# A change to a kernel

A Trainium2 kernel in raw Bass. Each change is traced through the code before it is run; then its result is given, and at the end why.

## The inputs

From the reference program:

~~~python
kernel_name = 'mk_hybrid_d1_jaxref_r4_0a09bd'
~~~

The reference program's inputs, by name, type and shape:

~~~text
L0_attn_a_sequence: float32 [1, 4096, 256]
L0_attn_a_A: float32 [256, 16]
L0_attn_a_W_B: float32 [16, 256]
L0_attn_a_b_B: float32 [16]
L0_attn_a_W_C: float32 [16, 256]
L0_attn_a_b_C: float32 [16]
L0_attn_a_W_Delta: float32 [1, 256]
L0_attn_a_b_Delta: float32 [1]
L0_attn_a_bias_Delta: float32 [1]
L0_attn_b_Wq: float32 [256, 256]
L0_attn_b_bq: float32 [256]
L0_attn_b_Wk: float32 [256, 256]
L0_attn_b_bk: float32 [256]
L0_attn_b_Wv: float32 [256, 256]
L0_attn_b_bv: float32 [256]
L0_attn_b_Wo: float32 [256, 256]
L0_attn_b_bo: float32 [256]
L0_ffn_theta: float32 [256, 256]
L0_ffn_phi: float32 [256, 256]
L0_ffn_theta_noise: float32 [256, 256]
L0_ffn_phi_noise: float32 [256, 256]
~~~

## The kernel

This version passes the check below. Parts that the changes do not touch are left out, as marked.

~~~python
from contextlib import ExitStack
import numpy as np
import concourse.bass as bass
from concourse import mybir
F32 = mybir.dt.float32
BF16 = mybir.dt.bfloat16
ACT = mybir.ActivationFunctionType
ALU = mybir.AluOpType
AXX = mybir.AxisListType.X
P = 128
S = 4096
D = 256
DH = D // P
NT = S // P
TPC = 4
CH = TPC * P
NC = S // CH
# ... lines 18 to 22 left out
NSC = S // SC
# ... lines 24 to 26 left out
H = 16
DK = D // H
EPS = 1e-5
NPART = 3
Q_SLOTS = (0, 0, 1, 1, 0, 2)
K_SLOTS = (0, 1, 0, 1, 2, 0)
Q_TWIN, K_TWIN = Q_SLOTS[:4], K_SLOTS[:4]
LANE = DK * len(Q_TWIN)
KR = DK * len(Q_SLOTS)
KM = KR + NPART
SCALE = 0.25
# ... lines 38 to 54 stand in the diff
ROUND = 1.5 * 2 ** 23
PI_IN = 3.1415925
class Chain:
    def __init__(self, eng, done, base=0):
        self.eng, self.done, self.base, self.n = eng, done, base, 0
    def link(self, ins):
# ... lines 61 to 65 left out
def make_sems(nc, ctx, stage, names):
    return [ctx.enter_context(nc.semaphore(f"{stage}_{n}")) for n in names.split()]
# ... lines 68 to 76 left out
def aggregate_stats(nc, mem, done):
    for t in range(NT):
        last = nc.vector.bn_aggr(mem.mv[:, t, :], mem.six[:, t, :])
    last.then_inc(done, 1)
def norm_and_project(nc, mem, io):
    with ExitStack() as ctx:
        def sb(name, shape, dt):
            return ctx.enter_context(nc.sbuf_tensor(name, shape, dt))
# ... lines 85 to 91 left out
        std = sb("np_std", [P, NT, 1], F32)
# ... lines 93 to 95 left out
        tp = ctx.enter_context(nc.psum_tensor("np_tp", [P, DH, CH], F32))
        pb = ctx.enter_context(nc.psum_tensor("np_proj", [P, 2, 3, CH], F32))
        (loaded, consts, pool_step, gather_step, sums_done, stats_done, std_ready, rstd_ready, xn_ready, t_ready, xnt_ready,
         hi_ready, rest_ready, mid_ready, lo_ready, proj_ready, proj_read, neg_ready, exp_ready, ln_ready, bias_ready,
         soft_added, angles_loaded, angle_step, table_step) = make_sems(
            nc, ctx, "np", "loaded consts poolstep gatherstep sums stats std rstd xn t xnt hi rest mid lo proj projread neg "
            "exp ln bias softadded anglesloaded anglestep tablestep")
        x_loaded = make_sems(nc, ctx, "np", " ".join(f"x{i}" for i in range(NC)))
        def tiles(i):
            return slice(i * TPC, (i + 1) * TPC)
        def cols(i):
            return slice(i * CH, (i + 1) * CH)
        def quarter(q):
            return slice(q * SC, (q + 1) * SC)
        with nc.Block() as block:
            @block.sync
            def _(sp):
                xv = io.x.rearrange("a (t p) d -> (a p) t d", p=P)
                for i in range(NC):
# ... lines 115 to 123 left out
            def _(pool):
# ... lines 125 to 145 left out
                def what_hi_leaves(i):
# ... lines 147 to 149 left out
                    nc.gpsimd.tensor_tensor(rest[:, i % 2], xnt[:, i % 2], mem.xp[:, 0, :, cols(i)],
                                            ALU.subtract).then_inc(rest_ready, 1)
                for i in range(NC):
                    what_hi_leaves(i)
            @block.vector
            def _(dve):
# ... lines 156 to 175 left out
                def low(i):
                    dve.wait_ge(mid_ready, i + 1)
                    nc.vector.tensor_tensor(mem.xp[:, 2, :, cols(i)], rest[:, i % 2], mem.xp[:, 1, :, cols(i)],
# ... lines 179 to 183 left out
                def softplus(q):
                    dve.wait_ge(ln_ready, q + 1)
                    z = mem.delta[:, quarter(q)]
                    nc.vector.scalar_tensor_tensor(z, z, 0.0, mem.soft[:, q, :], ALU.max, ALU.add).then_inc(soft_added, 1)
                def gather_weights():
                    steps = Chain(dve, gather_step)
                    dve.wait_ge(loaded, 48)
                    nc.vector.tensor_tensor(bias[:, 2:3], bias[:, 2:3], bias[:, 3:4], ALU.add).then_inc(bias_ready, 1)
# ... lines 192 to 200 left out
                def angles():
                    dve.wait_ge(angles_loaded, 64)
                    angle.link(nc.vector.tensor_tensor(ang, ang, noise[:], ALU.add))
                    angle.link(nc.vector.tensor_scalar(turns[:], ang, 1 / TWO_PI, None, ALU.mult))
                    angle.link(nc.vector.tensor_scalar(turns[:, :, 0, :], turns[:, :, 0, :], 0.25, None, ALU.add))
                    angle.link(nc.vector.tensor_scalar(turns[:], turns[:], ROUND, None, ALU.add))
                    angle.link(nc.vector.tensor_scalar(turns[:], turns[:], -ROUND, None, ALU.add))
                def in_range():
                    for c in (C1, C2, C3):
                        angle.link(nc.vector.scalar_tensor_tensor(ang, turns[:], -c, ang, ALU.mult, ALU.add))
                    angle.link(nc.vector.tensor_scalar(ang[:, :, 0, :], ang[:, :, 0, :], np.pi / 2, None, ALU.add))
# ... lines 212 to 219 left out
                for i in range(NC):
                    if i + 2 < NC:
                        normalise(i + 2)
                    if i + 4 < NC:
# ... lines 224 to 238 left out
            def _(act):
# ... lines 240 to 243 left out
                def copy_turned(i):
# ... lines 245 to 248 left out
                    nc.scalar.activation(xnt[:, i % 2], tp[:], ACT.Copy).then_inc(xnt_ready, 1)
                def high(i):
                    act.wait_ge(xnt_ready, i + 1)
                    nc.scalar.activation(mem.xp[:, 0, :, cols(i)], xnt[:, i % 2], ACT.Copy).then_inc(hi_ready, 1)
                def middle(i):
                    act.wait_ge(rest_ready, i + 1)
                    nc.scalar.activation(mem.xp[:, 1, :, cols(i)], rest[:, i % 2], ACT.Copy).then_inc(mid_ready, 1)
# ... lines 256 to 318 left out
def selective_scan(nc, mem):
    with ExitStack() as ctx:
        def sb(name, shape, dt):
            return ctx.enter_context(nc.sbuf_tensor(name, shape, dt))
# ... lines 323 to 332 left out
        (xr_ready, w_done, decay_ready, less_ready, u_even, u_odd, scan_done, carry_saved, hc_done, y_done, y_copied, y_turned,
         x_added, exp_ready, ln_ready, soft_added) = make_sems(
            nc, ctx, "ss", "xr w decay less ueven uodd scan carry hc y ycopied yturned xadded exp ln softadded")
        LATE = NSC - 2
        with nc.Block() as block:
            @block.tensor
            def _(pe):
                def spread_x(c, j, n, turned=0):
                    if later(n):
                        pe.wait_ge(w_done, n)
                    if later(turned):
                        pe.wait_ge(x_added, turned)
# ... lines 345 to 357 left out
                def chunk(c, first, last_chunk):
                    for j in range(NJ):
# ... lines 360 to 371 left out
                        for b in range(SC // CH):
                            last = nc.tensor.matmul(
                                yb[32 * g:32 * g + 32, b * CH:(b + 1) * CH], mem.gather[:, j, :],
                                hc[:, j % 2, b * CH:(b + 1) * CH], start=(r == 0), stop=(r == 3),
                                tile_position=(0, 32 * g))
# ... lines 377 to 382 left out
            def _(act):
                act.sem_inc(scan_done, 2)
                act.sem_inc(y_turned, 1)
                def copy_y(k):
                    act.wait_ge(y_done, k * NJH + 2)
                    act.wait_ge(y_turned, k)
                    nc.scalar.activation(ysb[:], yb[:], ACT.Copy).then_inc(y_copied, 1)
# ... lines 390 to 396 left out
                def chunk(c, first, last_chunk):
                    for j in range(NJ):
# ... lines 399 to 407 left out
                        if j % 2:
# ... lines 409 to 411 left out
                            nc.scalar.activation(less[:], decay[:, 1, :], ACT.Copy, bias=-1.0).then_inc(less_ready, 1)
# ... lines 413 to 419 left out
            def _(dve):
                def add_y(k, tile, half):
                    dve.wait_ge(y_turned, k + 1)
                    xs = mem.x[:, bass.ds(tile, TPS), half * P:(half + 1) * P]
                    nc.vector.tensor_tensor(xs, ty, xs, ALU.add).then_inc(x_added, 1)
# ... lines 425 to 433 left out
                def softplus(q):
                    dve.wait_ge(ln_ready, q - LATE + 1)
                    z = mem.delta[:, q * SC:(q + 1) * SC]
                    nc.vector.scalar_tensor_tensor(z, z, 0.0, mem.soft[:, q, :], ALU.max, ALU.add).then_inc(soft_added, 1)
                def chunk(c, first, last_chunk):
                    for j in range(NJ):
# ... lines 440 to 449 left out
                        nc.vector.tensor_tensor_scan(st[:, b, :], decay[:, b, :], u[:, b, :], mem.carry[:, j:j + 1],
                                                     ALU.mult, ALU.add).then_inc(scan_done, 1)
# ... lines 452 to 487 left out
UT = 2
NU_F = NT // UT
class FfnUnits:
    def __init__(self, nc, mem, ctx, stage, xn, xnt, sq, amp, tp, ri):
        def sb(name, shape):
            return ctx.enter_context(nc.sbuf_tensor(f"{stage}_{name}", shape, F32))
        self.nc, self.mem = nc, mem
# ... lines 495 to 499 left out
        (self.std_ready, self.rstd_ready, self.xn_ready, self.t_ready, self.xnt_ready, self.ri_ready, self.sq_ready,
         self.sum_ready, self.amp_ready, self.x_ready, self.stats_done, self.sums_done) = make_sems(
# ... lines 502 to 507 left out
    def act_copy_turned(self, act, u):
# ... lines 509 to 511 left out
        self.nc.scalar.activation(self.xnt(u), self.tp(u), ACT.Copy).then_inc(self.xnt_ready, 1)
# ... lines 513 to 546 left out
    def dve_add_squares(self, dve, u):
        dve.wait_ge(self.sq_ready, u + 1)
        sq = self.sq(u)
        self.nc.vector.tensor_tensor(sq[:, :, 0, :], sq[:, :, 0, :], sq[:, :, 1, :], ALU.add).then_inc(self.sum_ready, 1)
    def dve_add_amp(self, dve, u):
        dve.wait_ge(self.amp_ready, u + 1)
        xs = self.mem.x[:, u * UT:(u + 1) * UT, :]
        self.nc.vector.tensor_tensor(xs, xs, self.amp(u), ALU.add).then_inc(self.x_ready, 1)
# ... lines 555 to 574 left out
def ffn(nc, mem, stage):
    with ExitStack() as ctx:
        def sb(name, shape):
            return ctx.enter_context(nc.sbuf_tensor(f"{stage}_{name}", shape, F32))
# ... lines 579 to 628 left out
def attention_project(nc, mem, io):
    with ExitStack() as ctx:
        def sb(name, shape, dt):
            return ctx.enter_context(nc.sbuf_tensor(name, shape, dt))
        NU = 2 * DH
# ... lines 634 to 650 left out
        trig_loaded = make_sems(nc, ctx, "ap", "trig0 trig1 trig2 trig3")
        (loaded, trig_here, std_ready, rstd_ready, xn_ready, t_ready, xnt_ready, v_ready, v_read, qk_ready,
         cross_ready, swap_ready, own_ready, roped_ready, hi_ready, rest_ready, mid_ready, lo_ready, stats_done) = make_sems(
            nc, ctx, "ap", "loaded trighere std rstd xn t xnt v vread qk cross swap own roped hi rest mid lo stats")
        stored = make_sems(nc, ctx, "ap", "stored0 stored1 stored2 stored3")
        with nc.Block() as block:
            @block.sync
            def _(sp):
# ... lines 659 to 670 left out
                for i in range(0, NC):
                    for n in range(NU):
                        a, h = n // DH, n % DH
                        sp.wait_ge(lo_ready, i * NU + n + 1)
                        for s in range(2):
                            sp.dma_start(
                                mem.qk_parts[a, :, h * HP:(h + 1) * HP, s, bass.ts(i, CH)].rearrange("s p t -> p s t"),
                                parts[s * HP:(s + 1) * HP, n]).then_inc(stored[n], 16)
                for s in stored:
                    sp.wait_ge(s, 32 * NC)
            @block.scalar
            def _(act):
                act.wait_ge(stats_done, 1)
                nc.scalar.activation(std[:], mem.mv[:, :, 1:2], ACT.Sqrt, bias=mem.eps[:, 0:1]).then_inc(std_ready, 1)
                def copy_turned(i, b):
# ... lines 686 to 688 left out
                    nc.scalar.activation(xnt[:, b], tp[:], ACT.Copy).then_inc(xnt_ready, 1)
                def swap(g, n):
# ... lines 691 to 693 left out
                    nc.scalar.activation(swapped[0:HP, n], cross[HP:P, n], ACT.Copy)
                    nc.scalar.activation(swapped[HP:P, n], cross[0:HP, n], ACT.Copy).then_inc(swap_ready, 1)
                def high(g, n):
                    act.wait_ge(roped_ready, g + 1)
                    if later(g - NU + 1):
                        act.wait_ge(stored[n], (g - n) * (32 // NU))
                    nc.scalar.activation(parts[:, n, 0], roped[:, n], ACT.Copy).then_inc(hi_ready, 1)
                def middle(g, n):
                    act.wait_ge(rest_ready, g + 1)
                    nc.scalar.activation(parts[:, n, 1], rest[:, n], ACT.Copy).then_inc(mid_ready, 1)
# ... lines 704 to 716 left out
                ends_apart(act, NC // 2, pair)
                high(NC * NU - 1, NU - 1)
                middle(NC * NU - 2, NU - 2)
                middle(NC * NU - 1, NU - 1)
            @block.gpsimd
            def _(pool):
# ... lines 723 to 738 left out
                ends_apart(pool, NC, chunk)
                low(NC * NU - 1, NU - 1)
            @block.vector
            def _(dve):
# ... lines 743 to 750 left out
                def turn_pairs(g, n, i):
# ... lines 752 to 755 left out
                    nc.vector.scalar_tensor_tensor(cross[:, n], qb[:, n], b_qk[:, a, h:h + 1],
                                                   trig[:, 1, bass.ts(i, CH)], ALU.add, ALU.mult).then_inc(cross_ready, 1)
                    nc.vector.scalar_tensor_tensor(qb[:, n], qb[:, n], b_qk[:, a, h:h + 1],
                                                   trig[:, 0, bass.ts(i, CH)], ALU.add, ALU.mult).then_inc(own_ready, 1)
                def add_cross(g, n):
# ... lines 761 to 764 left out
                    nc.vector.tensor_tensor(roped[:, n], qb[:, n], swapped[:, n], ALU.add).then_inc(roped_ready, 1)
                def pair(p, first, last_pair):
                    for b in range(2):
# ... lines 768 to 773 left out
                        for k in range(TPC):
                            last = nc.vector.tensor_tensor(mem.v[:, i * TPC + k, :], vb[:, k, :], b_v[:], ALU.add)
# ... lines 776 to 788 left out
                ends_apart(dve, NC // 2, pair)
                add_cross(NC * NU - 1, NU - 1)
            @block.tensor
            def _(pe):
# ... lines 793 to 799 left out
                def pair(p, first, last_pair):
                    for b in range(2):
# ... lines 802 to 810 left out
                        for n in range(NU):
                            a, half, g = n // DH, n % DH, i * NU + n
                            if later(g - NU + 1):
                                pe.wait_ge(roped_ready, g - NU + 1)
                            for h in range(DH):
                                last = nc.tensor.matmul(qb[:, n, :], w_qk[:, a, h, half * P:(half + 1) * P],
# ... lines 817 to 822 left out
                ends_apart(pe, NC // 2, pair)
def attention(nc, mem, io, out):
    with ExitStack() as ctx:
        def sb(name, shape, dt):
            return ctx.enter_context(nc.sbuf_tensor(name, shape, dt))
        q_rows_f = sb("q_rows", [P, DH, QH], F32)
        k_rows = sb("k_rows", [P, 2, S], BF16)
        q_twin_f = sb("q_twin", [P, DH, QH], F32)
        q_rows, q_twin = q_rows_f[:].bitcast(BF16), q_twin_f[:].bitcast(BF16)
        k_twin = sb("k_twin", [P, 2, NC // 2, CH], BF16)
# ... lines 833 to 838 stand in the diff
        neg_parts = sb("neg_parts", [P, NPART, NT], BF16)
        max_rows = sb("max_rows", [NPART * NT, P], BF16)
        banks = ctx.enter_context(nc.psum_tensor("att_banks", [P, 8, CH], F32))
        sc, acc, mx = banks[:, 0:SB, :], banks[:, SB, :], banks[:, SB + 1:SB + 1 + MB, :]
        w_o = sb("w_o", [P, DH, D], F32)
        b_o = sb("b_o", [P, 1, D], F32)
        sums = sb("sums_half", [H * QC, 2, CH], F32)
        recip = sb("sums_recip", [H * QC, 2, CH], F32)
        to_rows = sb("to_rows", [H * QC, DH, QC, P], F32)
        att_half = (q_twin_f, q_rows_f)
        left = prob[:].rearrange("p a q -> p (a q)")
        def behind_prob(i, n, size, pattern, **sizes):
            return left[:, i + n * size:i + (n + 1) * size].rearrange(pattern, **sizes)
        units = FfnUnits(
            nc, mem, ctx, "f2",
# ... lines 854 to 857 left out
            tp=lambda u: banks[:, SB + u % 2, :].rearrange("p (h t) -> p h t", h=DH),
            ri=lambda u: banks[:, 2 + 4 * (u % 2):4 + 4 * (u % 2), :].rearrange("p k (a d) -> p k a d", a=2))
        (out_w_loaded, one_hot, bias_added, sums_loaded0, sums_loaded1, recip_ready, recip_rows_ready, att_ready, o_ready,
         o_added, out_stored) = make_sems(
            nc, ctx, "ao", "wloaded onehot bias sumsloaded0 sumsloaded1 recip rows att o added stored")
        sums_loaded = (sums_loaded0, sums_loaded1)
# ... lines 864 to 873 stand in the diff
        WIDE = 4
        TURN_STEP = (MAXU + TURN_AT - LEAD) // 4
        def units_done(b, u):
            return (b - 1) * MAXU + u + 1
        def lane_ready(b, u):
# ... lines 879 to 888 stand in the diff
            for n, part in enumerate(slots):
                if n >= skip:
                    r = base + n * DK
                    eng.dma_start(rows[r:r + DK, h % 2, cols],
                                  mem.qk_parts[which, part, h * (DK // 2):(h + 1) * (DK // 2), :, cols].rearrange(
                                      "r s t -> (r s) t")).then_inc(done, 16)
        def load_even_blocks(eng, h, done):
            for n, part in enumerate(K_TWIN):
                r = LANE + n * DK
                blocks = mem.qk_parts[1, part, h * (DK // 2):(h + 1) * (DK // 2), :, :].rearrange(
                    "r s (b o t) -> (r s) b o t", o=2, t=CH)
                eng.dma_start(k_twin[r:r + DK, h % 2, :, :], blocks[:, :, 0, :]).then_inc(done, 16)
        with nc.Block() as block:
            @block.sync
            def _(sp):
                def load(h):
                    load_rows(sp, q_rows, 0, 0, Q_SLOTS, h, rows_loaded)
# ... lines 906 to 960 stand in the diff
                ov = out.rearrange("a (t p) d -> (a p) t d", p=P)
                for i in range(NC):
                    tiles = slice(i * TPC, (i + 1) * TPC)
                    sp.wait_ge(units.x_ready, 2 * i + 2)
                    sp.dma_start(ov[:, tiles, :], mem.x[:, tiles, :]).then_inc(out_stored, 16)
                sp.wait_ge(out_stored, 16 * NC)
            @block.gpsimd
            def _(pool):
                nc.gpsimd.memset(v_ones[:], 1.0).then_inc(ones_set, 1)
                pool.wait_ge(ones_set, 1)
                nc.gpsimd.memset(k_rows[KR:P, :, :], 1.0).then_inc(ones_set, 1)
                pool.wait_ge(ones_set, 2)
                nc.gpsimd.memset(neg_parts[:], 0.0).then_inc(ones_set, 1)
                pool.wait_ge(ones_set, 3)
# ... lines 975 to 981 stand in the diff
                    nc.gpsimd.tensor_copy(neg_parts[:, 0, cols], neg_max[:]).then_inc(split_step, 1)
                    pool.wait_ge(split_step, b * 3 + 1)
                    nc.gpsimd.tensor_tensor(neg_rest[:], neg_max[:], neg_parts[:, 0, cols],
                                            ALU.subtract).then_inc(split_step, 1)
                    pool.wait_ge(split_step, b * 3 + 2)
                    nc.gpsimd.tensor_copy(neg_parts[:, 1, cols], neg_rest[:]).then_inc(split_step, 1)
                    pool.wait_ge(split_step, b * 3 + 3)
                    nc.gpsimd.tensor_tensor(neg_parts[:, 2, cols], neg_rest[:], neg_parts[:, 1, cols],
                                            ALU.subtract).then_inc(neg_ready, 1)
                def add_bias(i):
                    xs = mem.x[:, i * TPC:(i + 1) * TPC, :]
                    nc.gpsimd.tensor_tensor(xs, xs, b_o[:].to_broadcast([P, TPC, D]), ALU.add).then_inc(bias_added, 1)
                copy_v(0)
                copy_v(1)
                split_max(0)
                nc.gpsimd.memset(to_rows[:], 0.0).then_inc(one_hot, 1)
                pool.wait_ge(one_hot, 1)
                v = to_rows[:].rearrange("p h c (a r) -> p h c a r", r=DK)
                nc.gpsimd.affine_select(out=v, in_=v, compare_op=ALU.not_equal, fill=1.0, base=0,
                                        pattern=[[-QC * H // DH, DH], [-1, QC], [-QC, H // DH], [0, DK]],
                                        channel_multiplier=1).then_inc(one_hot, 1)
# ... lines 1003 to 1015 stand in the diff
                    q = p - MB
                    if q < 0:
                        b, q = b - 1, q + SLOTS
                    if b == 0:
                        return
                    if q == TURN_AT:
                        pe.wait_ge(max_copied, b)
                    else:
                        pe.wait_ge(dve_read, units_done(b, q - (1 if q > TURN_AT else 0)))
                def max_product(out, h, t, c):
                    q, par = slice(t * P, (t + 1) * P), h % 2
                    if c % 2 == 0:
                        return nc.tensor.matmul(out, q_twin[LANE:P, par, q], k_twin[LANE:P, par, c // 2, :],
                                                start=True, stop=True)
# ... lines 1030 to 1076 stand in the diff
                    if j == 1:
                        score_low(h, t, j).then_inc(half_low, 1)
                    else:
                        score_high(h, t, j).then_inc(half_high, 1)
                def second_half(h, t, j):
                    if j == 1:
                        pe.wait_ge(half_low, h * STEPS + (t + 1))
                        score_high(h, t, j).then_inc(s_high, 1)
                    else:
# ... lines 1086 to 1101 stand in the diff
                    pe.wait_ge(recip_ready, half + 1)
                    if r >= MB:
                        pe.wait_ge(att_ready, r - MB + 1)
                    nc.tensor.matmul(mx[:, r % MB, :], to_rows[:, dh, c, :], recip[:, half, :], start=True,
                                     stop=True).then_inc(recip_rows_ready, 1)
                def out_unit(i):
                    half, first = i // (NU_F // 2), i % (NU_F // 2) * UT
                    pe.wait_ge(att_ready, half * QC * DH + (first // TPC + 1) * DH)
                    if i >= 2:
                        pe.wait_ge(o_added, i - 1)
                    for k in range(UT):
                        for h in range(DH):
                            last = nc.tensor.matmul(sc[:, i % 2, k * D:(k + 1) * D],
# ... lines 1115 to 1133 stand in the diff
                    first_half(nh, nt, 1)
                    max_stream(b, u + 1)
                    first_half(nh, nt, 2)
                    second_half(nh, nt, 0)
                    first_half(nh, nt, 3)
                    max_stream(b, u + 2)
                    second_half(nh, nt, 1)
                    second_half(nh, nt, 2)
                    second_half(nh, nt, 3)
# ... lines 1143 to 1145 left out
                    elif h > 0:
                        weigh(h - 1, STEPS - 1)
                pe.wait_ge(ones_set, 3)
                pe.wait_ge(first_loaded, FIRST_LOAD)
                for u in range(MAXU):
# ... lines 1151 to 1153 left out
                    max_product(wide_banks(g)[:, u % WIDE, :], 0, u // NC, u % NC).then_inc(first_ready, 1)
                pe.wait_ge(rest_loaded, REST_LOAD)
                pe.wait_ge(first_read, MAXU // WIDE)
                for u in range(LEAD):
                    if u == TURN_AT:
# ... lines 1159 to 1164 left out
                for h in range(H):
                    for t in range(STEPS):
                        step(h, t)
                weigh(H - 1, STEPS - 1)
                for i in range(NU_F // 2):
# ... lines 1170 to 1176 stand in the diff
                    units.pe_products(pe, u)
                    if u < NU_F // 2:
                        out_unit(NU_F // 2 + u)
# ... lines 1180 to 1196 stand in the diff
                        n = 4 * t + j
                        if j == 1:
                            act.wait_ge(s_high, h * STEPS + (t + 1))
                        else:
# ... lines 1201 to 1209 stand in the diff
                load_rows(act, k_rows, 0, 1, K_SLOTS, 0, rest_loaded, skip=len(K_TWIN))
                copy_turned(0)
# ... lines 1212 to 1218 stand in the diff
                for u in range(NU_F):
                    if u > 0:
                        units.act_roots(act, u - 1)
                    if u + 2 < NU_F:
                        units.act_deviations(act, u + 2)
                    if u + 1 < NU_F:
                        units.act_copy_turned(act, u + 1)
                    units.act_square(act, u)
                units.act_roots(act, NU_F - 1)
            @block.vector
            def _(dve):
# ... lines 1230 to 1236 stand in the diff
                    if b > 0:
                        dve.wait_ge(dve_read, units_done(b, MAXU - 1))
                        dve.wait_ge(neg_ready, b)
                    else:
                        dve.wait_ge(first_read, MAXU // WIDE)
                    nc.vector.tensor_reduce(neg_max[:], parts, AXX, ALU.max, negate=True).then_inc(low_ready, 1)
                dve.wait_ge(ones_set, 3)
                for g in range(MAXU // WIDE):
                    dve.wait_ge(first_ready, (g + 1) * WIDE)
                    t, m = g // (NC // WIDE), g % (NC // WIDE)
# ... lines 1247 to 1255 stand in the diff
                    dve.wait_ge(sums_loaded[half], 16)
                    nc.vector.reciprocal(recip[:, half, :], sums[:, half, :]).then_inc(recip_ready, 1)
                def weigh_row(r):
                    half, c, dh = r // (QC * DH), r // DH % QC, r % DH
                    if dh == 0:
                        dve.wait_ge(att_loaded[half * QC + c], 16)
                    dve.wait_ge(recip_rows_ready, r + 1)
                    att = att_half[half][:, dh, c * CH:(c + 1) * CH]
                    nc.vector.tensor_tensor(att, mx[:, r % MB, :], att, ALU.mult).then_inc(att_ready, 1)
                def add_out(i):
# ... lines 1266 to 1268 left out
                    nc.vector.tensor_tensor(xs, sc[:, i % 2, :].rearrange("p (k d) -> p k d", k=UT), xs,
                                            ALU.add).then_inc(o_added, 1)
                reciprocals(0)
                for r in range(QC * DH):
# ... lines 1273 to 1281 left out
                dve.wait_ge(pv_done, H * STEPS)
# ... lines 1283 to 1289 left out
                for r in range(QC * DH, 2 * QC * DH):
# ... lines 1291 to 1303 left out
def hybrid_kernel(nc, io, out):
    with ExitStack() as ctx:
        def sb(name, shape, dt, where=ctx):
            return where.enter_context(nc.sbuf_tensor(name, shape, dt))
        mem = Mem()
        mem.x = sb("x_res", [P, NT, D], F32)
        mem.six = sb("bn_six", [P, NT, 6], F32)
        mem.mv = sb("mean_var", [P, NT, 2], F32)
        mem.rstd = sb("rstd", [P, NT, 1], F32)
        mem.ident = sb("ident", [P, P], F32)
        mem.ident_b = sb("ident_b", [P, P], BF16)
        mem.eps = sb("eps", [P, 1], F32)
        mem.w_ffn = sb("w_ffn", [P, DH, 2 * D], F32)
        with ExitStack() as scan:
            mem.xp = sb("x_parts", [P, NPART, DH, S], BF16, scan)
            mem.b_rep = sb("b_rep", [P, S], F32, scan)
            mem.c_rep = sb("c_rep", [P, S], F32, scan)
            mem.delta = sb("delta", [P, S], F32, scan)
# ... lines 1322 to 1329 left out
        mem.qk_parts = nc.dram_tensor("qk_parts", [2, NPART, D // 2, 2, S], BF16, kind="Internal").ap()
        attn = ExitStack()
        mem.v = sb("v_all", [P, NKT, D], F32, attn)
        attention_project(nc, mem, io)
        mem.att_t = nc.dram_tensor("att_t", [D, S], F32, kind="Internal").ap()
        mem.sums = nc.dram_tensor("att_sums", [2, H * QC, CH], F32, kind="Internal").ap()
        attention(nc, mem, io, out)
        attn.close()
def rope_tables():
    freq = (1.0 / np.float32(10000.0) ** (np.arange(0, DK, 2, dtype=np.float32) / np.float32(DK))).astype(np.float32)
    ang = (np.arange(S, dtype=np.float32)[None, :] * freq[:, None]).astype(np.float32)
    cos, sin = np.tile(np.cos(ang), (P // DK, 1)), np.tile(np.sin(ang), (P // DK, 1))
    return np.stack([np.concatenate([cos, cos]), np.concatenate([sin, -sin])]).astype(np.float32)
def kernel(**inputs):
# ... lines 1344 to 1346 left out
    halves = lambda w: w.reshape(*w.shape[:-1], DH, P // DK, 2, DK // 2).swapaxes(-3, -2)
# ... lines 1348 to 1369 left out
    out = nc.dram_tensor("out", (1, S, D), F32, kind="ExternalOutput").ap()
# ... lines 1371 to 1373 left out
~~~

## The check

Each version is built for the chip and then run in the instruction-level simulator with its race detector on. The run must end, and the outputs must be finite and agree with the reference within bounds. A version can fail by a data race, a semaphore race, a deadlock, NaN or inf, wrong values, a read of memory that it has not written, or a refusal by the build. The simulator fills memory that was never written with NaN and refuses most reads of bytes that still belong to an earlier tile.

## Change 1, to the kernel above

~~~diff
--- before.py
+++ after.py
@@ -38,17 +38,19 @@
 QH = S // 2
 QC = QH // CH
 NKT = S // P
-STEPS = 2 * NKT
+QB = S // 4
+NB = 4 * H
+BS = NKT // 2
+STEPS = 4 * BS
 SB = 4
 MB = 3
 VW = 32
 PBUF = 4
-QT = QH // P
+QT = QB // P
 MAXU = QT * NC
 LEAD = 19
 TURN_AT = 7
 SLOTS = MAXU + 1
-RECIP_FROM = 12
 TWO_PI = 2 * np.pi
 C1, C2 = 6.28125, float(np.float32(TWO_PI - 6.28125))
 C3 = TWO_PI - C1 - C2
@@ -833,6 +835,7 @@
         v_ones = sb("v_ones", [P, 2, NKT, VW], F32)
         prob = sb("prob", [P, PBUF, QH], F32)
         acc_sb = sb("acc_sb", [P, 2, CH], F32)
+        acc_odd = sb("acc_odd", [P // 2, CH], F32)
         part_max = sb("part_max", [P, 2, QT, NC], F32)
         neg_max = sb("neg_max", [P, QT], F32)
         neg_rest = sb("neg_rest", [P, QT], F32)
@@ -864,10 +867,10 @@
         att_loaded = make_sems(nc, ctx, "ao", " ".join(f"att{i}" for i in range(NC)))
         (first_loaded, rest_loaded, rows_loaded, ones_set, v_ready, first_ready, first_read, even_ready, odd_ready, dve_read,
          low_ready, split_step, neg_ready, turn_ready, max_copied, max_moved, half_low, half_high, s_low, s_high, exp_done,
-         pv_done, acc_read, stored0, stored1) = make_sems(
+         pv_done, acc_read, odd_moved, odd_copied, acc_summed) = make_sems(
             nc, ctx, "at", "firstloaded restloaded rowsloaded ones v firstready firstread evenready oddready dveread low "
-            "splitstep neg turnready maxcopied maxmoved halflow halfhigh slow shigh exp pv accread stored0 stored1")
-        stored = (stored0, stored1)
+            "splitstep neg turnready maxcopied maxmoved halflow halfhigh slow shigh exp pv accread oddmoved oddcopied accsummed")
+        stored = make_sems(nc, ctx, "at", "stored0 stored1 stored2 stored3")
         LOAD = 16 * 2 * (len(Q_SLOTS) + len(Q_TWIN))
         FIRST_LOAD = 16 * 4 * len(Q_TWIN)
         REST_LOAD = 16 * (2 * len(Q_TWIN) + 2 * (len(Q_SLOTS) - len(Q_TWIN)))
@@ -879,10 +882,10 @@
             return (b - 1) * (MAXU // 2) + u // 2 + 1
         def position(u):
             return u + (1 if u >= TURN_AT else 0)
-        def unit_bank(u):
-            return position(u) % MB
-        def turned():
-            return mx[:, TURN_AT % MB, :].bitcast(BF16)[0:NPART * NT, 0:P]
+        def unit_bank(b, u):
+            return (b * SLOTS + position(u)) % MB
+        def turned(b):
+            return mx[:, (b * SLOTS + TURN_AT) % MB, :].bitcast(BF16)[0:NPART * NT, 0:P]
         def wide_banks(g):
             return banks[:, g % 2 * WIDE:(g % 2 + 1) * WIDE, :]
         def load_rows(eng, rows, base, which, slots, h, done, skip=0, cols=slice(0, S)):
@@ -906,55 +909,61 @@
                     load_rows(sp, k_rows, 0, 1, K_SLOTS, h, rows_loaded)
                     load_rows(sp, q_twin, LANE, 0, Q_TWIN, h, rows_loaded)
                     load_even_blocks(sp, h, rows_loaded)
-                def store(h, half):
-                    sp.wait_ge(acc_read, 2 * h + half + 1)
-                    for j in range(4):
-                        sp.dma_start(mem.att_t[h * DK:(h + 1) * DK, half * QH + j * CH:half * QH + (j + 1) * CH],
-                                     acc_sb[32 * j:32 * j + DK, half, :]).then_inc(stored[half], 16)
-                    sp.dma_start(mem.sums[half, h * QC:(h + 1) * QC, :],
-                                 acc_sb[DK:DK + 97:32, half, :]).then_inc(stored[half], 16)
+                def store(b, last=False):
+                    h, q = b // 4, b % 4
+                    if not last:
+                        sp.wait_ge(acc_read, b + 1)
+                        sp.dma_start(acc_odd[:], acc_sb[P // 2:P, b % 2, :]).then_inc(odd_moved, 16)
+                    sp.wait_ge(acc_summed, b + 1)
+                    for j in range(2):
+                        c = 2 * q + j
+                        sp.dma_start(mem.att_t[h * DK:(h + 1) * DK, c * CH:(c + 1) * CH],
+                                     acc_sb[32 * j:32 * j + DK, b % 2, :]).then_inc(stored[q], 16)
+                    r = h * QC + q % 2 * 2
+                    sp.dma_start(mem.sums[q // 2, r:r + 2, :], acc_sb[DK:DK + 33:32, b % 2, :]).then_inc(stored[q], 16)
                 def load_weighed(half):
-                    sp.wait_ge(stored[half], 16 * 5 * H)
+                    for q in (2 * half, 2 * half + 1):
+                        sp.wait_ge(stored[q], 16 * 3 * H)
                     sp.dma_start(sums[:, half, :], mem.sums[half]).then_inc(sums_loaded[half], 16)
                     for c in range(QC):
                         i = half * QC + c
                         sp.dma_start(att_half[half][:, :, c * CH:(c + 1) * CH],
                                      mem.att_t[:, i * CH:(i + 1) * CH].rearrange("(h p) t -> p h t", p=P)
                                      ).then_inc(att_loaded[i], 16)
-                def move_max(h, half):
-                    sp.wait_ge(max_copied, 2 * h + half + 1)
+                def move_max(b):
+                    h, q = b // 4, b % 4
+                    sp.wait_ge(max_copied, b + 1)
                     for n in range(NPART):
-                        sp.dma_start(q_rows[KR + n:KR + n + 1, h % 2, half * QH:(half + 1) * QH]
+                        sp.dma_start(q_rows[KR + n:KR + n + 1, h % 2, q * QB:(q + 1) * QB]
                                      .rearrange("o (t q) -> o t q", q=P),
-                                     max_rows[n * NT + half * QT:n * NT + (half + 1) * QT, :]).then_inc(max_moved, 16)
-                now, then = slice(0, QH), slice(QH, S)
+                                     max_rows[n * NT + q * QT:n * NT + (q + 1) * QT, :]).then_inc(max_moved, 16)
+                now, then = slice(0, QB), slice(QB, S)
                 load_rows(sp, q_rows, 0, 0, Q_TWIN, 0, first_loaded, cols=now)
                 load_rows(sp, q_twin, LANE, 0, Q_TWIN, 0, first_loaded, cols=now)
                 load_rows(sp, q_rows, 0, 0, Q_TWIN, 0, rest_loaded, cols=then)
                 load_rows(sp, q_twin, LANE, 0, Q_TWIN, 0, rest_loaded, cols=then)
                 load_rows(sp, q_rows, 0, 0, Q_SLOTS, 0, rest_loaded, skip=len(Q_TWIN))
-                move_max(0, 0)
+                move_max(0)
                 sp.dma_start(w_o[:], io.w_o.rearrange("(h p) o -> p h o", p=P)).then_inc(out_w_loaded, 16)
                 sp.dma_start(b_o[:, 0, :], io.b_o).then_inc(out_w_loaded, 16)
-                for h in range(H):
-                    if h == 0:
+                for b in range(NB - 1):
+                    h = b // 4
+                    if b == 0:
                         sp.wait_ge(first_ready, 1)
                         load(1)
-                    elif h < H - 1:
+                    elif b % 4 == 0 and h < H - 1:
                         sp.wait_ge(s_low, h * (3 * STEPS))
                         sp.wait_ge(s_high, h * STEPS)
-                        sp.wait_ge(even_ready, lane_ready(2 * h - 1, MAXU - 2))
-                        sp.wait_ge(odd_ready, lane_ready(2 * h - 1, MAXU - 1))
+                        sp.wait_ge(even_ready, lane_ready(b - 1, MAXU - 2))
+                        sp.wait_ge(odd_ready, lane_ready(b - 1, MAXU - 1))
                         load(h + 1)
-                    if h > 0:
-                        store(h - 1, 1)
-                    move_max(h, 1)
-                    store(h, 0)
-                    if h < H - 1:
-                        move_max(h + 1, 0)
-                sp.wait_ge(even_ready, lane_ready(2 * H - 1, MAXU - 2))
+                    if b > 0:
+                        store(b - 1)
+                    move_max(b + 1)
+                sp.wait_ge(even_ready, lane_ready(NB - 1, MAXU - 2))
                 load_weighed(0)
-                store(H - 1, 1)
+                store(NB - 2)
+                store(NB - 1, last=True)
                 sp.wait_ge(s_low, H * (3 * STEPS))
                 sp.wait_ge(s_high, H * STEPS)
                 load_weighed(1)
@@ -975,7 +984,7 @@
                 def copy_v(h):
                     nc.gpsimd.tensor_copy(v_ones[:, h % 2, :, 0:DK], mem.v[:, :, h * DK:(h + 1) * DK]).then_inc(v_ready, 1)
                 def split_max(b):
-                    cols = slice(b % 2 * QT, (b % 2 + 1) * QT)
+                    cols = slice(b % 4 * QT, (b % 4 + 1) * QT)
                     pool.wait_ge(low_ready, b + 1)
                     if b >= 1:
                         pool.wait_ge(turn_ready, b)
@@ -1003,13 +1012,23 @@
                 pool.wait_ge(out_w_loaded, 32)
                 for i in range(NC):
                     add_bias(i)
-                for h in range(H):
-                    split_max(2 * h + 1)
-                    if h < H - 1:
-                        split_max(2 * h + 2)
-                    if h < H - 2:
-                        pool.wait_ge(pv_done, (h + 1) * STEPS)
-                        copy_v(h + 2)
+                def add_odd(b):
+                    if b < NB - 1:
+                        pool.wait_ge(odd_moved, 16 * (b + 1))
+                    else:
+                        pool.wait_ge(odd_copied, 1)
+                        pool.wait_ge(acc_read, NB)
+                    even = acc_sb[0:P // 2, b % 2, :]
+                    nc.gpsimd.tensor_tensor(even, even, acc_odd[:], ALU.add).then_inc(acc_summed, 1)
+                for b in range(NB):
+                    if b > 0:
+                        add_odd(b - 1)
+                    if b > 0 and b % 4 == 0 and b // 4 + 1 < H:
+                        pool.wait_ge(pv_done, b * BS)
+                        copy_v(b // 4 + 1)
+                    if b + 1 < NB:
+                        split_max(b + 1)
+                add_odd(NB - 1)
             @block.tensor
             def _(pe):
                 def bank_free(b, p):
@@ -1030,47 +1049,44 @@
                     return nc.tensor.matmul(out, q_rows[0:LANE, par, q], k_rows[0:LANE, par, c * CH:(c + 1) * CH],
                                             start=True, stop=True)
                 def max_unit(b, u):
-                    if u == 0 and b % 2 == 0:
-                        pe.wait_ge(rows_loaded, b // 2 * LOAD)
+                    if u == 0 and b % 4 == 0:
+                        pe.wait_ge(rows_loaded, b // 4 * LOAD)
                     bank_free(b, position(u))
-                    mm = max_product(mx[:, unit_bank(u), :], b // 2, b % 2 * QT + u // NC, u % NC)
+                    mm = max_product(mx[:, unit_bank(b, u), :], b // 4, b % 4 * QT + u // NC, u % NC)
                     mm.then_inc(odd_ready if u % 2 else even_ready, 1)
                 def turn_max(b):
-                    if b == 2 * H - 1:
+                    if b == NB - 1:
                         pe.wait_ge(dve_read, units_done(b, MAXU - 1))
                     else:
                         bank_free(b + 1, TURN_AT)
                     pe.wait_ge(neg_ready, b + 1)
-                    nc.tensor.transpose(turned(), neg_parts[:].rearrange("p s t -> p (s t)"),
+                    nc.tensor.transpose(turned(b + 1), neg_parts[:].rearrange("p s t -> p (s t)"),
                                         mem.ident_b[:]).then_inc(turn_ready, 1)
                 def max_stream(b, u):
-                    if u == MAXU + TURN_AT and b + 1 < 2 * H:
+                    if u == MAXU + TURN_AT and b + 1 < NB:
                         turn_max(b + 1)
                     b, u = (b + 1, u) if u < MAXU else (b + 2, u - MAXU)
-                    if b < 2 * H:
+                    if b < NB:
                         max_unit(b, u)
+                def operands(h, t, j, rows):
+                    kt, c = 2 * (t % BS) + j // 2, 2 * (t // BS) + j % 2
+                    return (k_rows[rows, h % 2, kt * P:(kt + 1) * P], q_rows[rows, h % 2, c * CH:(c + 1) * CH])
                 def score_low(h, t, j):
-                    half, kt, n = t // NKT, t % NKT, 4 * t + j
-                    q0 = half * QH + j * CH
-                    return nc.tensor.matmul(sc[:, n % SB, :], k_rows[0:LANE, h % 2, kt * P:(kt + 1) * P],
-                                            q_rows[0:LANE, h % 2, q0:q0 + CH], start=(j == 1), stop=(j != 1))
+                    k, q = operands(h, t, j, slice(0, LANE))
+                    return nc.tensor.matmul(sc[:, (4 * t + j) % SB, :], k, q, start=(j == 1), stop=(j != 1))
                 def score_high(h, t, j):
-                    half, kt, n = t // NKT, t % NKT, 4 * t + j
-                    q0 = half * QH + j * CH
-                    return nc.tensor.matmul(sc[:, n % SB, :], k_rows[LANE:KM, h % 2, kt * P:(kt + 1) * P],
-                                            q_rows[LANE:KM, h % 2, q0:q0 + CH], start=(j != 1), stop=(j == 1))
+                    k, q = operands(h, t, j, slice(LANE, KM))
+                    return nc.tensor.matmul(sc[:, (4 * t + j) % SB, :], k, q, start=(j != 1), stop=(j == 1))
                 def bank_weighed(h, t, j):
-                    if t % NKT == 0 and j == 0:
-                        pe.wait_ge(max_moved, (2 * h + t // NKT + 1) * 16 * NPART)
+                    if t % BS == 0 and j == 0:
+                        pe.wait_ge(max_moved, (4 * h + t // BS + 1) * 16 * NPART)
                     done = h * (4 * STEPS) + (4 * t + j + 1 - SB)
                     if done > 0:
                         pe.wait_ge(exp_done, done)
                 def score(h, t, j):
-                    half, kt, n = t // NKT, t % NKT, 4 * t + j
-                    q0 = half * QH + j * CH
                     bank_weighed(h, t, j)
-                    nc.tensor.matmul(sc[:, n % SB, :], k_rows[0:KM, h % 2, kt * P:(kt + 1) * P],
-                                     q_rows[0:KM, h % 2, q0:q0 + CH], start=True,
+                    k, q = operands(h, t, j, slice(0, KM))
+                    nc.tensor.matmul(sc[:, (4 * t + j) % SB, :], k, q, start=True,
                                      stop=True).then_inc(s_high if j == 1 else s_low, 1)
                 def first_half(h, t, j):
                     bank_weighed(h, t, j)
@@ -1086,16 +1102,16 @@
                         pe.wait_ge(half_high, h * (3 * STEPS) + (3 * t + max(j, 1)))
                         score_low(h, t, j).then_inc(s_low, 1)
                 def weigh(h, t):
-                    half, kt = t // NKT, t % NKT
+                    b, kp = 4 * h + t // BS, t % BS
                     if t == 0:
                         pe.wait_ge(v_ready, h + 1)
-                    if kt == 0 and 2 * h + half > 0:
-                        pe.wait_ge(acc_read, 2 * h + half)
+                    if kp == 0 and b > 0:
+                        pe.wait_ge(acc_read, b)
                     pe.wait_ge(exp_done, h * (4 * STEPS) + 4 * t + 4)
-                    for i in range(4):
-                        last = nc.tensor.matmul(acc[32 * i:32 * i + VW, :], v_ones[:, h % 2, kt, :],
-                                                prob[:, t % PBUF, i * CH:(i + 1) * CH], start=(kt == 0),
-                                                stop=(kt == NKT - 1), tile_position=(0, 32 * i))
+                    for j in range(4):
+                        last = nc.tensor.matmul(acc[32 * j:32 * j + VW, :], v_ones[:, h % 2, 2 * kp + j // 2, :],
+                                                prob[:, t % PBUF, j * CH:(j + 1) * CH], start=(kp == 0),
+                                                stop=(kp == BS - 1), tile_position=(0, 32 * j))
                     last.then_inc(pv_done, 1)
                 def recip_row(r):
                     half, c, dh = r // (QC * DH), r // DH % QC, r % DH
@@ -1115,19 +1131,19 @@
                                                     att_half[half][:, h, (first + k) * P:(first + k + 1) * P],
                                                     w_o[:, h, :], start=(h == 0), stop=(h == DH - 1))
                     last.then_inc(o_ready, 1)
-                def last_half_step(t, nt):
+                def last_block_step(t, nt):
                     if nt is not None:
                         for j in range(4):
                             score(H - 1, nt, j)
-                    kt = t - NKT
-                    if RECIP_FROM <= kt < RECIP_FROM + 2 * QC * DH and kt % 2 == 0:
-                        recip_row((kt - RECIP_FROM) // 2)
+                    kp = t - (STEPS - BS)
+                    if kp % 2 and kp > 0:
+                        recip_row(kp // 2)
                     weigh(H - 1, t - 1)
                 def step(h, t):
-                    b, u = 2 * h + t // NKT, LEAD + 4 * (t % NKT)
+                    b, u = 4 * h + t // BS, LEAD + 4 * (t % BS)
                     nh, nt = (h, t + 1) if t < STEPS - 1 else (h + 1, 0)
-                    if (h, t) >= (H - 1, NKT - 1):
-                        last_half_step(t, nt if nh < H else None)
+                    if (h, t) >= (H - 1, STEPS - BS - 1):
+                        last_block_step(t, nt if nh < H else None)
                         return
                     max_stream(b, u)
                     first_half(nh, nt, 0)
@@ -1170,7 +1186,7 @@
                     out_unit(i)
                 for r in range(QC * DH, 2 * QC * DH):
                     recip_row(r)
-                pe.wait_ge(acc_read, 2 * H)
+                pe.wait_ge(acc_read, NB)
                 units.pe_turn(pe, 0)
                 pe.wait_ge(att_ready, 2 * QC * DH)
                 for u in range(NU_F):
@@ -1180,17 +1196,19 @@
             @block.scalar
             def _(act):
                 def copy_block(b):
-                    act.wait_ge(pv_done, (b + 1) * NKT)
+                    act.wait_ge(pv_done, (b + 1) * BS)
+                    if b == NB - 1:
+                        nc.scalar.activation(acc_odd[:], acc[P // 2:P, :], ACT.Copy).then_inc(odd_copied, 1)
                     if b >= 2:
-                        act.wait_ge(stored[b % 2], b // 2 * (16 * 5))
+                        act.wait_ge(stored[(b - 2) % 4], ((b - 2) // 4 + 1) * (16 * 3))
                     nc.scalar.activation(acc_sb[:, b % 2, :], acc[:], ACT.Copy).then_inc(acc_read, 1)
                 def copy_turned(b):
                     if b > 0:
                         act.wait_ge(max_moved, b * (16 * NPART))
                     act.wait_ge(turn_ready, b + 1)
-                    nc.scalar.activation(max_rows[:], turned(), ACT.Copy).then_inc(max_copied, 1)
+                    nc.scalar.activation(max_rows[:], turned(b + 1), ACT.Copy).then_inc(max_copied, 1)
                 def step(h, t):
-                    b, kt = 2 * h + t // NKT, t % NKT
+                    b, kp = 4 * h + t // BS, t % BS
                     if h * STEPS + t >= PBUF:
                         act.wait_ge(pv_done, h * STEPS + t - PBUF + 1)
                     for j in range(4):
@@ -1201,9 +1219,9 @@
                             act.wait_ge(s_low, h * (3 * STEPS) + (3 * t + max(j, 1)))
                         nc.scalar.activation(prob[:, t % PBUF, j * CH:(j + 1) * CH], sc[:, n % SB, :], ACT.Exp,
                                              scale=SCALE).then_inc(exp_done, 1)
-                    if kt == 1 and b > 0:
+                    if kp == 1 and b > 0:
                         copy_block(b - 1)
-                    if kt == TURN_STEP and b + 1 < 2 * H:
+                    if kp == TURN_STEP and b + 1 < NB:
                         copy_turned(b + 1)
                 load_rows(act, k_rows, 0, 1, K_TWIN, 0, first_loaded)
                 load_even_blocks(act, 0, first_loaded)
@@ -1212,7 +1230,7 @@
                 for h in range(H):
                     for t in range(STEPS):
                         step(h, t)
-                copy_block(2 * H - 1)
+                copy_block(NB - 1)
                 units.act_deviations(act, 0)
                 units.act_deviations(act, 1)
                 units.act_copy_turned(act, 0)
@@ -1230,7 +1248,8 @@
                 def max_units(b, first, end):
                     for u in range(first, end):
                         dve.wait_ge(odd_ready if u % 2 else even_ready, lane_ready(b, u))
-                        nc.vector.tensor_reduce(part_max[:, b % 2, u // NC, u % NC:u % NC + 1], mx[:, unit_bank(u), :], AXX,
+                        nc.vector.tensor_reduce(part_max[:, b % 2, u // NC, u % NC:u % NC + 1], mx[:, unit_bank(b, u), :],
+                                                AXX,
                                                 ALU.max).then_inc(dve_read, 1)
                 def row_max(b):
                     parts = part_max[:, b % 2, :, :] if b > 0 else part_max[:, 0, :, 0:NC // WIDE]
@@ -1247,9 +1266,9 @@
                     nc.vector.tensor_reduce(part_max[:, 0, t, m:m + 1], wide_banks(g), mybir.AxisListType.XY,
                                             ALU.max).then_inc(first_read, 1)
                 row_max(0)
-                for b in range(1, 2 * H):
+                for b in range(1, NB):
                     max_units(b, 0 if b == 1 else 1, MAXU)
-                    if b + 1 < 2 * H:
+                    if b + 1 < NB:
                         max_units(b + 1, 0, 1)
                     row_max(b)
                 def reciprocals(half):
~~~

### Trace

1. The hunks, in order.
 - Constants: QB=1024, NB=64, BS=16, STEPS=64 (unchanged), QT=8, MAXU=64, SLOTS=65.
 - `acc_odd` [64, 512] F32 is new, with semaphores `odd_moved`, `odd_copied`, `acc_summed` and four `stored`.
 - `unit_bank`/`turned` now take a block, so the `mx` banks rotate across blocks.
 - SP: `store`, `load_weighed`, `move_max` and the main loop go by 64 blocks.
 - Pool: `split_max` columns, `add_odd`, a new loop.
 - PE: max stream, `operands`, `weigh`, `last_block_step`.
 - ACT: `copy_block`, `copy_turned`. DVE: bank index and loop bound.

2. Bank rotation. Does `bank_free` still name the previous user? Slot b*65+p modulo 3 repeats after three slots, and `q = p - MB` steps back three, into block b-1 at `q + SLOTS` when negative. For b=2, p=0 the slot is 130, bank 1; the predecessor is q=62 of block 1, slot 127, bank 1, unit 61. `units_done(1, 61)` = 62 matches. `turn_max(b)` waits for position 7 of block b+1 and writes `turned(b + 1)`; ACT reads `turned(b + 1)`. A turn slot in block b waits `max_copied` b, the count after `copy_turned(b - 1)`. Consistent.

3. Stream timing. One step takes four stream positions (the fourth call falls in left-out lines). kp=0 starts at 19, kp=11 at 63, kp=15 ends at 82, which is unit 18 two blocks on; the next block starts at 19. The turn at 71 falls on kp=13, and TURN_STEP=(64+7-19)//4=13. The last turn, for block 63, is at h=15, t=45, before `last_block_step` begins at t=47. Its bank is (64*65+7)%3=0. Could `recip_row(0)`, also in bank 0, overwrite it? That row waits for `recip_ready`, which follows the sums load, which SP issues after `move_max(63)` has waited for `max_copied` 64. Closed.

4. Scores and values. j=0..3 take key tiles 2kp, 2kp, 2kp+1, 2kp+1 and query chunks c0, c1, c0, c1. `weigh` takes `2 * kp + j // 2` of `v_ones` into partitions 32j. Thus groups 0 and 2 belong to c0, and 1 and 3 to c1; adding partitions 64-127 to 0-63 is right. The store takes `acc_sb[32 * j:32 * j + DK]` for chunk 2q+j, and partitions 16 and 48 to sums rows h*4+(q%2)*2 and the next. Numerically sound.

5. Loads and counts. FIRST_LOAD=256 covers 16 DMAs, and block 0 now needs only 1024 columns, which `now` loads. LOAD=320 matches 20 DMAs; `max_unit` waits `b // 4 * LOAD`, so block 4 waits 320 for `load(1)`. At b=4h SP waits for the scores of heads below h and the last maxima of block 4h-1 before overwriting that parity. `copy_v(h+1)` at b=4h waits pv_done 64h, so head h-1 is finished with its slot. `max_moved` counts 48 per block, as waited.

6. Is there a cycle? In block b: ACT `copy_block(b-1)` at kp=1, SP moves the odd half, Pool `add_odd(b-1)`, then `split_max(b+1)`, PE turn at kp=13, ACT copy, SP `move_max(b+1)`, score of the next block at kp=15. Each arrow goes forward. At the end PE's `recip_row(0)` at t=49 needs stored[0] and stored[1] at 768, which blocks through 61 supply; `store(61)` is before `load_weighed(0)`. `recip_row` indices run 0 to 7 at kp=1,3,..,15; kp=-1 is excluded. No cycle.

7. `acc_sb` reuse. `copy_block(b)` waits stored[(b-2)%4] at ((b-2)//4+1)*48; for b=2 that is stored[0]≥48, block 0's three DMAs, issued after `acc_summed`. Both the odd move and the in-place add of block b-2 are therefore done. Closed by that wait.

8. `acc_odd` reuse for b<63. SP writes it for block b only after `sp.wait_ge(acc_summed, b)` in the previous `store`, so Pool's read of the previous contents is complete. Closed.

9. `acc_odd` for block 63. Here the writer is ACT: `act.wait_ge(pv_done, (b + 1) * BS)` (1024), then at once `nc.scalar.activation(acc_odd[:], acc[P // 2:P, :], ACT.Copy)`. Block 62's use is SP's DMA into `acc_odd` (odd_moved 1008) and Pool's `add_odd(62)` read (acc_summed 63). What orders these before ACT's write? The wait on `stored[1]` comes after the write, and covers block 61 only. ACT itself waits on no `acc_summed`, `odd_moved` or stored[2] before it.

10. Is there an indirect path through pv_done? PE's last `weigh` calls need `exp_done`, `v_ready` and `acc_read` 63. `acc_read` 63 is ACT's own copy of block 62 and precedes the DMA rather than following it. `recip_row(7)` needs `recip_ready` and `att_ready` 5, which reach `sums_loaded` and `att_loaded`. SP issues those loads in `load_weighed(0)`, ahead of `store(NB - 2)`; their completion says nothing of block 62's move or add. `acc_summed` is waited on only in SP's `store`; after 63 SP signals stored[2], which only `load_weighed(1)` still awaits, and its reciprocals and rows follow the last `weigh` on PE. Pool signals only `acc_summed` there. No printed edge leads to ACT. The Trainium skill's overview says the engines run in parallel and synchronise only through semaphores, so the pair stays unordered, however much time some fourteen steps usually give.

11. Remaining places. The ACT copy from PSUM partitions 64-127 to SBUF partitions 0-63 starts on quadrant bounds, the form `swap` also uses. Pool's add has all operands in SBUF on partitions 0-63. `add_odd(63)` waits both `odd_copied` and `acc_read` 64. `acc_odd` adds 2 KiB while `part_max` shrinks; growth is small. The skip of the DMA in `store(NB-1, last=True)` is matched by the odd_copied branch.

12. Weighing. Banks, values, counts and progress hold. The fault left is ACT's last write to `acc_odd` against block 62's DMA write and Pool read, without a happens-before edge on any schedule. A detector going by ordering should report it; only one looking at actual overlap would let it by. A data race is forecast.

Verdict before the run: it fails with a data race (chance of passing: 14 in 100).

### Result

The version failed with a data race.

~~~text
RaceCondition: Single-core race (core 0)
WRITE(acc_odd) without proper synchronization with prior op READ(acc_odd) which is Pool instruction #756, but this WRITE is only synchronized with Pool instructions through #755.
Prior Instruction I-7949 :  PL TensorTensor wait:S[at_oddmoved]>=1008 out=[dt.float32@acc_sb_set:[[1024, 64], [1, 512]]] in=[dt.float32@acc_sb_set:[[1024, 64], [1, 512]], dt.float32@acc_odd_set:[[512, 64], [1, 512]]] op=AluOpType.add  update:S[at_accsummed]++1
Current Instruction I-47752 : ACT Activation wait:S[at_pv]>=1024 out=[dt.float32@acc_odd_set:[[512, 64], [1, 512]]] in=[dt.float32@att_banks_set+264192:[[4096, 64], [1, 512]], 0, 1, 0] func=ActivationFunctionType.Copy  update:S[at_oddcopied]++1
~~~

## Trying a fix

Step 9 found it: Pool #756 (I-7949, `odd_moved` 1008) is `add_odd(62)` reading `acc_odd`, while ACT I-47752 overwrites it on `pv_done` 1024 alone. ACT must first wait for `acc_summed` 63, which covers both that read and the DMA write before it.

~~~diff
--- before.py
+++ after.py
@@ -1199,4 +1199,5 @@
                     act.wait_ge(pv_done, (b + 1) * BS)
                     if b == NB - 1:
+                        act.wait_ge(acc_summed, b)
                         nc.scalar.activation(acc_odd[:], acc[P // 2:P, :], ACT.Copy).then_inc(odd_copied, 1)
                     if b >= 2:
~~~

With b = 63 the wait asks for 63 additions, the last being the named read; its own `odd_moved` wait brings the DMA write in too. No cycle: SP issues block 62's move after `acc_read` 63, which ACT signalled at kp=1, and neither `load_weighed(0)` nor `add_odd(62)` needs ACT's last copy. Increment 64 waits for `odd_copied`, so it follows the new wait. The remaining risk is a second fault that this one hid, likely in left-out lines. Chance of passing: 85 in 100.

The patched version passed the check.

The patched version passed, so the race on `acc_odd` is gone and no second fault shows in the simulator; it was not run on a chip. The patch cures the fault and adds the order that was missing. It gives up letting ACT's last two copies of `acc` start before `add_odd(62)` is done, and keeps the whole change.

## Why change 1 failed

The rule is the check's demand for a happens-before edge, and the Trainium skill's overview gives its ground: engines run in parallel and meet only through semaphores. Before the change `acc_odd` did not exist, and one ACT copy with SP's stores emptied `acc`.

On a chip nothing printed prevents the overwrite, which would corrupt block 62's sum; some fourteen steps usually lie between, so damage depends on timing (not run).

The trace in hindsight. The forecast was right, by the real cause. Step 9 decided it, and step 10 rightly ruled out a path through `pv_done`. Step 9 also paired the write with SP's DMA; the message names only the Pool read.

One sentence of step 9 is too broad: ACT does wait on stored[2] before the write, in `copy_block(60)` at 15*48 = 720, but that covers only blocks through 58, so the forecast stands. Step 3 rested partly on a left-out stream call. The patched version's pass bears out steps 2 to 6 on bank rotation, values, counts and progress, for the simulator.

To carry over. When the last trip of a loop fills a shared buffer from a different engine than the earlier trips, check that the new writer is ordered after the buffer's previous reader, by its own wait or through a chain of waits that reaches it; the waits on the old writer's queue alone do not carry over.
